# A change to a kernel

A Trainium2 kernel in raw Bass. Each change is traced through the code before it is run; then its result is given, and at the end why.

## The inputs

From the reference program:

~~~python
kernel_name = 'mk_vit_tower_cls_d2_tok_img1024_r4_761f64'
~~~

The reference program's inputs, by name, type and shape:

~~~text
x: float32 [16, 3, 96, 96]
cls_tok: float32 [1, 1, 256]
L0_tok_Wp: float32 [768, 256]
L0_tok_bp: float32 [256]
L0_tok_ln1_g: float32 [768]
L0_tok_ln1_b: float32 [768]
L0_tok_ln2_g: float32 [256]
L0_tok_ln2_b: float32 [256]
L0_attn_Wq: float32 [256, 256]
L0_attn_bq: float32 [256]
L0_attn_Wk: float32 [256, 256]
L0_attn_bk: float32 [256]
L0_attn_Wv: float32 [256, 256]
L0_attn_bv: float32 [256]
L0_attn_Wo: float32 [256, 256]
L0_attn_bo: float32 [256]
L0_ffn_centroids: float32 [8, 256]
L0_ffn_ln_g: float32 [8, 256]
L0_ffn_ln_b: float32 [8, 256]
L0_ffn_w1: float32 [8, 1024, 256]
L0_ffn_b1: float32 [8, 1024]
L0_ffn_w2: float32 [8, 256, 1024]
L0_ffn_b2: float32 [8, 256]
L1_attn_w_q: float32 [256, 256]
L1_attn_w_k: float32 [256, 256]
L1_attn_w_v: float32 [256, 256]
L1_attn_w_o: float32 [256, 256]
L1_ffn_router_w: float32 [256, 8]
L1_ffn_router_b: float32 [8]
L1_ffn_w1: float32 [8, 256, 2048]
L1_ffn_w2: float32 [8, 1024, 256]
~~~

## The kernel

This version passes the check below. Parts that the changes do not touch are left out, as marked.

~~~python
from contextlib import ExitStack
import numpy as np
import concourse.bass as bass
from concourse import mybir
P = 128
IMAGES, CHANNELS, SIDE, PATCH = 16, 3, 96, 16
GRID = SIDE // PATCH
SEQ = GRID * GRID + 1
TOKENS = IMAGES * SEQ
TILES = -(-TOKENS // P)
ROWS = TILES * P
D = 256
# ... lines 13 to 15 left out
HEADS, HD = 16, 16
PAIRS = IMAGES // 2
PW = 2 * SEQ
HALF = TOKENS // 2
QPAD = 64
EXPERTS, FF = 8, 1024
# ... lines 22 to 25 left out
EARLY1, RING1 = 2, 4
STATIC = EXPERTS - 2
WIN = P
SPILLS = (TOKENS - 1) // WIN
LAST_BLOCK = STATIC + 1 + SPILLS
# ... lines 31 to 36 stand in the diff
HALF_EVEN = 12582912.0
F32 = mybir.dt.float32
BF16 = mybir.dt.bfloat16
I32 = mybir.dt.int32
ALU = mybir.AluOpType
ACT = mybir.ActivationFunctionType
AX = mybir.AxisListType
def constant_columns():
# ... lines 45 to 47 left out
    angle = np.outer(np.arange(SEQ, dtype=np.float32), inv_freq.astype(np.float32))
# ... lines 49 to 51 left out
    causal = np.where(np.arange(SEQ)[None, :] > q[:, None], NEG, 0.0)
    valid = (token < TOKENS)
    image = np.where(valid, token // SEQ, -1)
    is_patch = valid & (token % SEQ != 0)
# ... lines 56 to 84 left out
    for name, table in tables.items():
# ... lines 86 to 91 left out
def vit_tower(nc, xp, cls_ln2b, Wp, ln1, bp, ln2_g, const, const_rows, wa0, ba0, wo0, bo0, cent, w1_0, w2_0, par_0, b2_0,
              wa1, router, router_b, w1_1, w2_1, out):
    with ExitStack() as ctx:
        def sb(name, shape, dt=F32):
            return ctx.enter_context(nc.sbuf_tensor(name, shape, dt))
        def sem(name):
            return ctx.enter_context(nc.semaphore(name))
# ... lines 99 to 102 left out
        def table(name, rows=P):
            a, b = CONST_AT[name]
            return cst[0:rows, a:b]
        cst_rows = sb("cst_rows", CONST_ROWS.shape)
        image_of, patch_row = cst_rows[:, 0:ROWS], cst_rows[0:2, ROWS:2 * ROWS]
        ident = table("ident")
        identb = sb("identb", [P, P], BF16)
        causal_b = sb("causal_b", [P, 8 * SEQ], BF16)
# ... lines 111 to 115 left out
        wide = late[:, TILES * PD:TILES * PD + IMAGES * D]
        rest = late[:, TILES * PD + IMAGES * D:]
        patchT = wide[:, 0:PC * ROWS].rearrange("p (t c n) -> p t c n", c=PC, n=P)
        vD = wide[0:PW].rearrange("p (i d) -> p i d", d=D)
        wp_s = sb("wp_s", [P, PC, D])
        ln1_s = sb("ln1_s", [P, 2, PC])
# ... lines 122 to 128 stand in the diff
        wa0_s = sb("wa0_s", [P, DC, 3, D])
        ba0_s = sb("ba0_s", [P, 3, DC])
        wo0_s = sb("wo0_s", [P, DC, D])
        bo0_s = sb("bo0_s", [P, D])
        cent_s = sb("cent_s", [P, DC, EXPERTS])
# ... lines 134 to 142 left out
        vT = xd_z[:].rearrange("p a t d -> p (a t d)")[:, 0:DC * IMAGES * 2 * SEQ].rearrange(
            "p (c i o k) -> p c i o k", c=DC, i=IMAGES, o=2)
# ... lines 145 to 148 left out
        mv3 = sb("mv3", [P, 3, TILES, 2])
        veps3 = sb("veps3", [P, 3, TILES])
        rstd3 = sb("rstd3", [P, 3, TILES])
        stats = sb("stats", [P, TILES, 3, 6])
        mv = sb("mv", [P, TILES, 2])
        veps_both = sb("veps_both", [P, 2, TILES])
        rstd_both = sb("rstd_both", [P, 2, TILES])
        shift_both = sb("shift_both", [P, 2, TILES])
        veps, rstd = veps_both[:, 0], rstd_both[:, 0]
        wraw = sb("wraw", [P, 2 * EXPERTS])
# ... lines 159 to 164 stand in the diff
        inv_s = sb("inv_s", [P, TILES])
        act_s = sb("act_s", [P, TILES])
        spread = sb("spread", [P, TILES, P])
        invT = sb("invT", [P, ROWS])
# ... lines 169 to 177 left out
        kM = rest[:, 2 * 8 * P + 4 * D:2 * 8 * P + 4 * D + 16 * DC * SEQ].rearrange("p (b c j a k) -> p b c j a k", b=2, c=DC, j=2, a=4)
        sc = sb("sc", [P, 2, 2, 8 * SEQ])
        prob = sb("prob", [P, 2, HEADS, SEQ])
# ... lines 181 to 184 left out
        lmax = sb("lmax", [P, TILES])
        lexp = sb("lexp", [P, TILES, EXPERTS])
        gate = sb("gate", [P, TILES])
        r1 = sb("r1", [P, TILES, EXPERTS + 1])
# ... lines 189 to 195 stand in the diff
        winexp = sb("winexp", [P, SPILLS + 3])
        winexp_i = sb("winexp_i", [P, SPILLS + 5], I32)
        slot_f = sb("slot_f", [P, TILES])
        slot_i = sb("slot_i", [P, TILES], I32)
# ... lines 200 to 216 left out
        psum = ctx.enter_context(nc.psum_tensor("psum", [P, 8, 512], F32))
        block = None
        S = {}
        def s(name):
            if name not in S:
                S[name] = sem(name)
            return S[name]
        class Chain:
# ... lines 225 to 230 left out
            def post(self, ins):
                ins.then_inc(self.sem, 1)
                self.n += 1
                return self.n
            def until(self, ticket):
                self.eng.wait_ge(self.sem, ticket)
# ... lines 237 to 245 left out
        def loads(sp):
# ... lines 247 to 253 left out
            for dst, src in ((bp_s, bp), (ln2g_s, ln2_g)):
                sp.dma_start(dst[:], src.rearrange("(a d) -> a d", a=1).to_broadcast([P, D])).then_inc(s("in_bias"), 16)
# ... lines 256 to 260 left out
            sp.dma_start(bo0_s[:], bo0.rearrange("(a d) -> a d", a=1).to_broadcast([P, D])).then_inc(s("in_attn0"), 16)
            sp.dma_start(cent_s[:], cent[:]).then_inc(s("in_moe0"), 16)
            sp.dma_start(par_s[:, 0:EXPERTS, :], par_0.rearrange("e p n -> p e n")).then_inc(s("in_moe0"), 16)
            sp.dma_start(b2_last, b2_0[EXPERTS - 1:EXPERTS, :].to_broadcast([P, D])).then_inc(s("in_moe0"), 16)
            sp.dma_start(wa1_s[:], wa1[:]).then_inc(s("in_attn1"), 16)
            sp.dma_start(router_s[:], router[:]).then_inc(s("in_moe1"), 16)
            sp.dma_start(routerb_s[:], router_b.rearrange("(a d) -> a d", a=1).to_broadcast([P, EXPERTS])).then_inc(s("in_moe1"), 16)
# ... lines 268 to 270 left out
        def zeros_sync(sp):
            sp.wait_ge(s("zeros"), 1)
            for slots in (slots_in, slots_out):
                sp.dma_start(slots[:, :].rearrange("(w p) d -> p w d", p=P),
                             zero[:].rearrange("p (o d) -> p o d", o=1).to_broadcast([P, SLOTS // P, D])).then_inc(s("slots_zeroed"), 16)
        ZEROED = 32
        def norm_for_experts(dve, do, layer, add):
            counted = {}
            for i in range(1 - layer, TILES + 2):
                if i < TILES:
                    add(i).then_inc(s("h_added"), 1)
# ... lines 282 to 284 left out
                if i >= 2:
                    do.until(counted[i - 2])
                    last = do.post(nc.vector.bn_aggr(mv[:, i - 2, :], stats[:, i - 2, 0:1, :]))
            do.until(last)
            if layer == 0:
                nc.vector.tensor_scalar(veps_both[:, 1], mv[:, :, 1], 1.0 + EPS, EPS * EPS, ALU.mult, ALU.add).then_inc(s("veps_ready"), 1)
            nc.vector.tensor_scalar(veps[:], mv[:, :, 1], EPS, None, ALU.add).then_inc(s("veps_ready"), 1)
        def shifts_vector(dve, kind, eps_done):
            dve.wait_ge(s("rstd_ready"), eps_done)
            nc.vector.scalar_tensor_tensor(out=shift_both[:, kind], in0=rstd_both[:, kind], scalar=-1.0, in1=mv[:, :, 0],
                                           op0=ALU.mult, op1=ALU.mult).then_inc(s("shift_ready"), 1)
        ON_SCALAR = 3
        def rows_vector(layer):
            kind, dst = (1, xd) if layer == 0 else (0, x)
            for i in range(ON_SCALAR, TILES):
                nc.vector.tensor_scalar(dst[:, i, :], h[:, i, :], mv[:, i, 0:1], rstd_both[:, kind, i:i + 1],
                                        ALU.subtract, ALU.mult).then_inc(s("rows_normed"), 1)
        def rows_scalar(act, layer):
            kind, dst = (1, xd) if layer == 0 else (0, x)
            act.wait_ge(s("shift_ready"), 1 + 2 * layer)
            for i in range(ON_SCALAR):
# ... lines 306 to 319 stand in the diff
            do(nc.vector.memset(qW[:], 0.0))
            do(nc.vector.memset(r1[:], 0.5))
            do(nc.vector.memset(hot[:], 0.0))
            def centred(i):
                return sc[:, i % 2, 0, 0:D]
            def mean_of(kind, i):
                return mv3[:, POWERS_OF[kind], i, 0:1]
            def rstd_of(kind, i):
                return rstd3[:, POWERS_OF[kind], i:i + 1]
            def statistics(kind, i, src, groups=1):
                width = src.shape[-1] // groups
                for g in range(groups):
                    counted = do.post(nc.vector.bn_stats(stats[:, i, g, :], src[:, g * width:(g + 1) * width]))
                do.until(counted)
# ... lines 334 to 339 stand in the diff
                if stage == "patch":
                    dve.wait_ge(s(f"in_patch{i}"), 16)
                    statistics("patch", i, patches[:, i, :], groups=3)
                elif stage == "patch_norm":
                    power_done("patch", i)
                    if i == TILES - 1:
                        dve.wait_ge(s("patch_sum"), 2)
                        mean = patch_mean[:, 0:1]
                    else:
                        mean = mean_of("patch", i)
                    nc.vector.tensor_scalar(patches[:, i, :], patches[:, i, :], mean, rstd_of("patch", i),
                                            ALU.subtract, ALU.mult).then_inc(s("patch_normed"), 1)
                elif stage == "y":
# ... lines 353 to 355 left out
                    nc.vector.tensor_tensor(x[:, i, :], y_bank(i), bp_s[:], ALU.add).then_inc(s("y_read"), 1)
                    dve.wait_ge(s("y_read"), i + 1)
                    statistics("y", i, x[:, i, :])
                elif stage == "h":
                    power_done("y", i)
                    do(nc.vector.tensor_tensor(rstd_of("y", i), rstd_of("y", i), table("is_patch")[:, i:i + 1], ALU.mult))
                    do(nc.vector.scalar_tensor_tensor(out=centred(i), in0=x[:, i, :], scalar=mean_of("y", i), in1=ln2g_s[:],
                                                      op0=ALU.subtract, op1=ALU.mult))
                    dve.wait_ge(s("cls_ps"), i + 1)
                    nc.vector.scalar_tensor_tensor(out=h[:, i, :], in0=centred(i), scalar=rstd_of("y", i), in1=row_bank(i),
# ... lines 366 to 375 stand in the diff
                                            ALU.subtract, ALU.mult).then_inc(s("x_normed"), 1)
        def residual_bias_vector(dve, do):
            dve.wait_ge(s("in_attn0"), 64)
            dve.wait_ge(s("in_const"), 32)
            dve.wait_ge(s("x_normed"), TILES - EMBED_ON_SCALAR)
            dve.wait_ge(s("x_scaled"), EMBED_ON_SCALAR)
            for i in range(TILES):
                last = do.post(nc.vector.tensor_tensor(h[:, i, :], h[:, i, :], bo0_s[:], ALU.add))
            do.until(last)
            nc.vector.tensor_copy(last_rows[:], table("last_slot")).then_inc(s("last_rows"), 1)
# ... lines 386 to 390 left out
        def embed_gpsimd(pool):
            pool.wait_ge(s("in_first"), 16)
            measured = 0
            for kind, i in EMBED_POWERS:
                k = POWERS_OF[kind]
                if (kind, i) == ("patch", TILES - 1):
                    pool.wait_ge(s("patch_var"), 1)
                    nc.gpsimd.tensor_scalar(veps3[:, k, i:i + 1], patch_var[:], EPS, None, ALU.add).then_inc(s("pool_own"), 1)
                    pool.wait_ge(s("pool_own"), 1)
                else:
                    measured += 1
                    pool.wait_ge(s("veps_ready"), measured)
                nc.gpsimd.tensor_tensor(rstd3[:, k, i:i + 1], veps3[:, k, i:i + 1], table("minus_half")[:, 0:1],
                                        ALU.pow).then_inc(s("rstd_ready"), 1)
        def two_banks(c):
            b = 2 * (c % 2)
            return psum[:, b:b + 2, :].rearrange("p b n -> p (b n)")[:, 0:ROWS]
        def row_bank(i):
            return psum[:, 5 + (i + 1) // 2, (i + 1) % 2 * D:(i + 1) % 2 * D + D]
# ... lines 410 to 416 stand in the diff
            return psum[:, 2 + g % 3, c % TURN * P:(c % TURN + 1) * P]
        def embed_scalar(act, do):
            junk = prob[:].rearrange("p b n k -> p (b n k)")[:, 0:PD]
            def gain_turned(i):
                for c in range(PC):
                    if c % TURN == 0:
                        act.wait_ge(s("patchT_ps"), (i * PC + c) // TURN + 1)
                    nc.scalar.activation(patchT[:, i, c, :], turned_part(i, c), ACT.Identity, bias=ln1_s[:, 1, c:c + 1],
                                         scale=ln1_s[:, 0, c:c + 1]).then_inc(s("patchT"), 1)
            def measure(i):
                act.wait_ge(s(f"in_patch{i}"), 16)
                do(nc.scalar.activation(junk, patches[:, i, :], ACT.Copy, accum_out=patch_sum[:]))
                nc.scalar.activation(patch_mean[:, 0:1], patch_sum[:], ACT.Copy, scale=1.0 / PD).then_inc(s("patch_sum"), 1)
                nc.scalar.activation(patch_mean[:, 1:2], patch_sum[:], ACT.Copy, scale=-float(PD) ** -1.5).then_inc(s("patch_sum"), 1)
                act.wait_ge(s("patch_sum"), 2)
                nc.scalar.activation(junk, patches[:, i, :], ACT.Square, bias=patch_mean[:, 1:2], scale=float(PD) ** -0.5,
                                     accum_out=patch_var[:]).then_inc(s("patch_var"), 1)
            act.wait_ge(s("zeros"), 1)
            nc.scalar.activation(patch_mean[:, 0:1], zero[:, 0:1], ACT.Identity)
# ... lines 436 to 438 left out
            nc.scalar.activation(identb[:], ident, ACT.Copy)
            gain_turned(1)
            measure(TILES - 1)
            for i in range(2, TILES):
                gain_turned(i)
                if i == 3:
# ... lines 445 to 452 stand in the diff
            nc.scalar.activation(ones_b[:], table("ones"), ACT.Copy)
            nc.scalar.activation(causal_b[:], table("causal"), ACT.Copy).then_inc(s("identb_ready"), 1)
        def turned_bank(i):
            return 2 + i if i < 3 else 10 - i
        def turn_embedded_tensor(pe, i):
            if i < EMBED_ON_SCALAR:
                pe.wait_ge(s("x_scaled"), i + 1)
            else:
                pe.wait_ge(s("x_normed"), i + 1 - EMBED_ON_SCALAR)
            for c in range(DC):
                last = nc.tensor.transpose(bank(turned_bank(i))[:, c * P:(c + 1) * P], x[:, i, c * P:(c + 1) * P], ident)
            last.then_inc(s("turned_ps"), 1)
        def turn_embedded_scalar(act, i):
            act.wait_ge(s("turned_ps"), i + 1)
            nc.scalar.activation(xT[:, :, i * P:(i + 1) * P], bank(turned_bank(i))[:, 0:DC * P].rearrange("p (c n) -> p c n", n=P),
                                 ACT.Copy).then_inc(s("turned"), 1)
        def embed_tensor(pe):
            def embed(i, first, end):
                if i >= 2 and first == 0:
                    pe.wait_ge(s("y_read"), i - 1)
# ... lines 473 to 499 left out
            for i in range(TILES):
                embed(i, 0, TURN)
                if i + 1 < TILES:
                    turn(i + 1)
# ... lines 504 to 511 stand in the diff
                last = nc.tensor.transpose(psum[:, i, c * P:(c + 1) * P], h[:, i, c * P:(c + 1) * P], ident)
            last.then_inc(s("turned_ps"), 1)
        def turn_scalar(act, dst, turned):
            for i in range(TILES):
                act.wait_ge(s("turned_ps"), turned * TILES + i + 1)
                nc.scalar.activation(dst[:, :, i * P:(i + 1) * P], psum[:, i, 0:DC * P].rearrange("p (c n) -> p c n", n=P),
                                     ACT.Copy).then_inc(s("turned"), 1)
        swapped = patches[:].rearrange("p t d -> p (t d)")[:, 2 * DC * ROWS:2 * DC * ROWS + 4 * HALF].rearrange("p (s n) -> p s n", n=HALF)
        def bank(b, parts=P):
            return psum[0:parts, b, :]
        def keep_warm(pe, b, count):
            for _ in range(count):
                nc.tensor.matmul(bank(b)[:, 0:8 * SEQ], identb[:], causal_b[:], start=True, stop=True)
        def attention(layer):
# ... lines 526 to 530 left out
            Q, K, V = 0, 1, 2
            halves = range(2)
            values = [("v", V, c, half) for half in halves for c in range(DC)]
# ... lines 534 to 536 left out
            if layer == 0:
                units = values[0:2] + queries_keys(0) + by_key[0:4] + values[2:4] + by_key[4:8] + queries_keys(1)
            else:
                units = values + queries_keys(0) + by_key + queries_keys(1)
            banks = 6 if layer == 0 else 8
            def read_count(upto, kind):
                return sum(unit[0] == kind for unit in units[:upto + 1])
            def unit_psum(n, parts=P):
                return psum[0:parts, unit_bank(n), :]
# ... lines 546 to 548 left out
            def project_tensor(pe, first=0, end=len(units)):
                for n in range(first, end):
                    unit = units[n]
                    if n >= banks and (layer == 1 or n < LATE + 2):
                        kind = units[n - banks][0]
                        pe.wait_ge(s(f"{kind}_read" + L), read_count(n - banks, kind))
# ... lines 555 to 562 stand in the diff
                        turn_embedded_tensor(pe, 4)
                    if layer == 0 and n == 10:
                        pe.wait_ge(s("turned"), TILES)
                    if unit[0] == "t":
                        p = unit[1]
# ... lines 568 to 579 left out
            def values_twice(c, half):
                return vT[:, c, half * IMAGES // 2:(half + 1) * IMAGES // 2, :, :]
# ... lines 582 to 614 left out
            def add_gpsimd(pool, half):
                for n in range(4 * half, 4 * half + 4):
                    pool.wait_ge(s("products"), n + 1)
                    nc.gpsimd.tensor_tensor(rotated_part(n), rotated_part(n), swapped[:, n % 4, :], ALU.add).then_inc(s("rotated"), 1)
# ... lines 619 to 622 left out
            def project_scalar(act):
                for n, unit in enumerate(units):
# ... lines 625 to 627 left out
                    if unit[0] == "v" and layer == 0:
                        _, g, c, half = unit
                        act.wait_ge(s("unit" + L), n + 1)
                        nc.scalar.activation(values_twice(c, half), twice(unit_psum(n)[:, 0:HALF]), ACT.Identity,
                                             bias=ba0_s[:, V, c:c + 1]).then_inc(s("v_read" + L), 1)
                    if unit[0] == "qk" and layer == 0:
                        _, g, c, half = unit
                        act.wait_ge(s("unit" + L), n + 1)
                        nc.scalar.activation(rotated_part(turns.index(unit)), unit_psum(n)[:, 0:HALF], ACT.Identity,
                                             bias=ba0_s[:, g, c:c + 1]).then_inc(s("qk_read" + L), 1)
                    if unit[0] == "t":
                        p = unit[1]
                        act.wait_ge(s("unit" + L), n + 1)
                        nc.scalar.activation(vD[:, 2 * p:2 * p + 2, :], unit_psum(n, PW).rearrange("p (j d) -> p j d", d=D),
                                             ACT.Copy).then_inc(s("t_read" + L), 1)
# ... lines 643 to 687 left out
            def tensor(pe):
                if layer == 0:
                    project_tensor(pe, 0, LATE + 2)
                    pe.wait_ge(s("t_read" + L), PAIRS)
                    pe.wait_ge(s("identb_ready"), 1)
# ... lines 693 to 697 left out
                for kind in ("qk", "t", "v"):
                    pe.wait_ge(s(f"{kind}_read" + L), read_count(len(units), kind))
# ... lines 700 to 736 left out
            def softmax_vector(dve, p, buf):
                heads = lambda a: a.rearrange("p r (n k) -> p r n k", k=SEQ)
                dve.wait_ge(s("sc_ps"), done + p + 1)
                nc.vector.reduce_max(smax[:, buf], heads(scores_psum(buf)), AX.X).then_inc(s("smax"), 1)
# ... lines 741 to 743 left out
                nc.vector.tensor_tensor(heads(sc[:, buf]), heads(scores_psum(buf)),
                                        smax[:, buf].rearrange("p r (n o) -> p r n o", o=1).to_broadcast([P, 2, 8, SEQ]),
                                        ALU.subtract).then_inc(s("sc_read"), 1)
            def output_vector(dve, p, buf):
                dve.wait_ge(s("o_ps"), done + p + 1)
                nc.vector.reciprocal(srec[:], bank(6 + buf)[:, DC * PW:2 * DC * PW]).then_inc(s("srec"), 1)
                dve.wait_ge(s("srec"), done + p + 1)
                dst = oT[:, :, bass.ds(p * PW, PW)]
                raw = bank(6 + buf)[:, 0:DC * PW].rearrange("p (c n) -> p c n", n=PW)
# ... lines 753 to 759 left out
            def vector(dve, do, first_tiles):
                if layer == 0:
                    rotate_vector(dve, 0)
                    residual_bias_vector(dve, do)
                else:
                    project_vector(dve)
                for p in range(2):
# ... lines 767 to 774 stand in the diff
                        p = u * 2 + b
                        softmax_vector(dve, p, b)
                        output_vector(dve, p - 2, b)
                first_tiles()
# ... lines 779 to 782 left out
            def spread_gpsimd(pool, p, buf):
                if not early(p):
                    pool.wait_ge(s("sc_ps"), done + p - 1)
                pair = lambda a: a[:, :, bass.ds(p * PW, PW)].rearrange("p c (j k) -> p c j k", k=SEQ)
                nc.gpsimd.tensor_copy(qW[:, buf, :, :, 0:SEQ], pair(qr))
                for c in range(DC):
                    last = nc.gpsimd.tensor_tensor(
                        kM[:, buf, c, :, :, :],
                        kr[:, c, bass.ds(p * PW, PW)].rearrange("p (j o k) -> p j o k", o=1, k=SEQ).to_broadcast([P, 2, 4, SEQ]),
                        table("head4").rearrange("p (o a u) -> p o a u", o=1, u=1).to_broadcast([P, 2, 4, SEQ]), ALU.mult)
# ... lines 793 to 805 left out
            def mask_values_scalar(act, p, buf):
                act.wait_ge(s("o_read"), read + p - 1)
                of_heads = lambda a, odd: a.rearrange("p j (n a d) -> p (j n) a d", a=2, d=HD)[:, :, odd, :]
                for odd in range(2):
                    last = nc.scalar.activation(of_heads(vM[:, buf], odd), of_heads(vD[:, bass.ds(p * 2, 2), :], odd), ACT.Copy,
                                                scale=table("head2", PW)[:, odd * HD:odd * HD + 1])
                last.then_inc(s("vM_ready"), 1)
            def scalar(act):
                def step(p, buf):
# ... lines 815 to 817 left out
                    nc.scalar.activation(prob[:, buf].rearrange("p n k -> p (n k)"), sc[:, buf].rearrange("p r n -> p (r n)"), ACT.Exp,
                                         scale=SCALE if layer == 0 else qk_scale[:, 0:1]).then_inc(s("exp"), 1)
# ... lines 820 to 826 left out
                    nc.scalar.activation(pT[:, buf], psum[0:PW, 4:6, :].rearrange("p b (g n) -> p (b g) n", n=P),
                                         ACT.Copy).then_inc(s("pT_ready"), 1)
# ... lines 829 to 840 left out
        def moe(layer):
# ... lines 842 to 860 left out
            def tail_windows(engine, body):
                engine.wait_ge(s("table"), 1 + layer)
# ... lines 863 to 890 left out
            def route_vector(dve, do):
# ... lines 892 to 901 left out
                else:
# ... lines 903 to 906 left out
                    nc.vector.tensor_tensor(lexp[:], lg[:], per_row(lmax[:]), ALU.subtract).then_inc(s("gate_in"), 1)
                mark = r1[:, :, 0:EXPERTS]
                do(nc.vector.tensor_tensor(mark, ranked, per_row(lmax[:]), ALU.is_equal))
                do(nc.vector.tensor_tensor(mark, mark, table("first").rearrange("p (t e) -> p t e", e=EXPERTS), ALU.mult))
# ... lines 911 to 913 left out
                picked = hot[:, 0:TILES, :]
                nc.vector.tensor_tensor(picked, mark, per_row(rsmall[:]), ALU.is_equal).then_inc(s("hot"), 1)
                rows_vector(layer)
                if layer == 0:
                    shifts_vector(dve, 0, NORMS + 2)
                    nc.vector.tensor_tensor(gate[:], lmax[:], rstd[:], ALU.mult).then_inc(s("gate_in"), 1)
# ... lines 920 to 947 left out
            def tables_vector(dve, do):
# ... lines 949 to 964 left out
                dve.sem_inc(s("table"), 1)
# ... lines 966 to 972 left out
            def route_scalar(act):
                rows_scalar(act, layer)
                if layer == 0:
                    act.wait_ge(s("shift_ready"), 2)
                    for i in range(TILES):
                        nc.scalar.activation(x[:, i, :], h[:, i, :], ACT.Identity, bias=shift_both[:, 0, i:i + 1],
                                             scale=rstd_both[:, 0, i:i + 1]).then_inc(s("skip_normed"), 1)
                act.wait_ge(s("gate_in"), 1 + layer)
                if layer == 0:
                    nc.scalar.activation(gate[:], gate[:], ACT.Exp, scale=-1.0).then_inc(s("gate_exp"), 1)
                else:
                    nc.scalar.activation(lexp[:], lexp[:], ACT.Exp).then_inc(s("gate_exp"), 1)
            def dispatch_gpsimd(pool):
# ... lines 986 to 1002 left out
                nc.gpsimd.tensor_tensor(stored[:], table("ones")[0:1, 0:1], table("ones")[0:1, 0:1], ALU.mult).then_inc(s("all_stored"), 1)
# ... lines 1004 to 1017 left out
            def load_b2(sp, e, b):
                if layer == 0:
                    sp.dma_start(b2_s[:, b, :], b2_0[bass.ds(e, 1), :].to_broadcast([P, D])).then_inc(s(f"b2_in{b}"), 16)
            def weights_sync(sp):
# ... lines 1022 to 1029 left out
                sp.dma_start(slot_of_token, slot_row.rearrange("p t -> (p t)").rearrange("(a n) -> a n", a=1).to_broadcast([P, ROWS])).then_inc(s("row_in"), 16)
# ... lines 1031 to 1054 left out
                sp.wait_ge(s("table"), 1 + layer)
# ... lines 1056 to 1065 left out
            def expert_tensor(pe):
# ... lines 1067 to 1137 left out
                for i in range(TILES):
                    nc.tensor.matmul(bank(1 + i)[:, 0:D], in_last[:, i * P:(i + 1) * P], zw_last[:], start=True, stop=True).then_inc(s("y_moe"), 1)
            def expert_vector(dve, do):
# ... lines 1141 to 1158 left out
                def rows_back(b, done, stored_count, b2_count):
# ... lines 1160 to 1162 left out
                    if layer == 0:
                        dve.wait_ge(s(f"b2_in{b}"), b2_count)
                        nc.vector.tensor_tensor(zw[:, b, :], bank(5 + b)[:, 0:D], b2_s[:, b, :], ALU.add).then_inc(s("z_ready" + L), 1)
                    else:
                        nc.vector.tensor_copy(zw[:, b, :], bank(5 + b)[:, 0:D]).then_inc(s("z_ready" + L), 1)
# ... lines 1168 to 1170 left out
                for e in range(STATIC):
# ... lines 1172 to 1191 left out
                    if e == 2:
                        dve.wait_ge(s("row_in"), 16 + 16 * layer)
                        nc.vector.tensor_scalar(in_last[:].rearrange("k (t p) -> k t p", p=P), slot_of_token.rearrange("k (p t) -> k t p", t=TILES), table("last_slot"), None, ALU.is_equal).then_inc(s("in_last"), 1)
# ... lines 1195 to 1211 left out
                if layer == 0:
                    dve.wait_ge(s("in_moe0"), 48)
                    nc.vector.tensor_tensor(zw_last[:], bank(0)[:, 0:D], b2_last, ALU.add).then_inc(s("z_last"), 1)
                else:
                    nc.vector.tensor_copy(zw_last[:], bank(0)[:, 0:D]).then_inc(s("z_last"), 1)
# ... lines 1217 to 1255 left out
        def weight_means_vector(dve):
            dve.wait_ge(s("columns_ps"), 2 * DC)
            nc.vector.tensor_copy(wraw[:], bank(7)[:, 484:500]).then_inc(s("wraw"), 1)
        def weight_scales_vector(dve, do):
            dve.wait_ge(s("wraw"), 1)
            do(nc.vector.tensor_scalar(wbar[:], wraw[:].rearrange("p (a e) -> p a e", e=EXPERTS), -1.0 / D, None, ALU.mult))
            for a, columns in enumerate((cent_s, router_s)):
                nc.vector.tensor_tensor(columns[:], columns[:], wbar[:, a:a + 1, :].to_broadcast([P, DC, EXPERTS]),
                                        ALU.add).then_inc(s("centred"), 1)
# ... lines 1265 to 1268 left out
        def quant_weights_vector(dve, do, part):
            for g in range(4):
                if part == 0:
                    step = do.post(nc.vector.tensor_scalar(wa1_s[:, :, g, :], wa1_s[:, :, g, :], wscale[:, g:g + 1], HALF_EVEN, ALU.mult, ALU.add))
                elif part == 1:
                    step = do.post(nc.vector.tensor_scalar(wa1_s[:, :, g, :], wa1_s[:, :, g, :], HALF_EVEN, 1.0, ALU.subtract, ALU.min))
                else:
                    step = do.post(nc.vector.tensor_scalar(wq1_s[:, :, g, :], wa1_s[:, :, g, :], -1.0, None, ALU.max))
            do.until(step)
            if part == 2:
                dve.sem_inc(s("wq1_ready"), 1)
        def quant_weights_tensor(pe):
            pe.wait_ge(s("in_moe0"), 48)
            pe.wait_ge(s("in_moe1"), 32)
            for a, columns in enumerate((cent_s, router_s)):
                for c in range(DC):
# ... lines 1285 to 1300 stand in the diff
            inverted = do.post(nc.vector.reciprocal(act_s[:], amax[:]))
            do.post(nc.vector.tensor_scalar(inv_s[:], amax[:], 1.0 / 127.0, None, ALU.mult))
            do.until(inverted)
            return nc.vector.scalar_tensor_tensor(out=act_s[:], in0=act_s[:], scalar=top, in1=scale, op0=ALU.mult, op1=ALU.mult)
        def on_scalar(i):
            return i in (1, 3)
        def round_vector(dve, do, tag, scaled):
            made = {}
            def first(i):
                if i < TILES and not on_scalar(i):
                    made[i] = do.post(scaled(i))
            first(0)
            first(2)
            for i in range(TILES):
                if on_scalar(i):
                    dve.wait_ge(s("scaled" + tag), i // 2 + 1)
                else:
                    do.until(made[i])
                nc.vector.tensor_scalar(xqb[:, i, :], z[:, i, :], HALF_EVEN, HALF_EVEN, ALU.add, ALU.subtract).then_inc(s("xq" + tag), 1)
                if i == 1:
                    first(4)
        def quant_rows_vector(dve, do, add):
            made, counted = {}, {}
            for i in range(TILES + 2):
                if i < TILES:
                    made[i] = do.post(add(i))
                if 1 <= i <= TILES:
                    do.until(made[i - 1])
                    counted[i - 1] = do.post(nc.vector.bn_stats(stats[:, i - 1, 0, :], h[:, i - 1, :]))
                if i >= 2:
                    do.until(counted[i - 2])
                    nc.vector.bn_aggr(mv[:, i - 2, :], stats[:, i - 2, 0:1, :]).then_inc(s("row_mean"), 1)
            dve.wait_ge(s("row_mean"), TILES)
            nc.vector.tensor_scalar(veps[:], mv[:, :, 1], EPS, None, ALU.add).then_inc(s("veps_ready"), 1)
            dve.wait_ge(s("veps_ready"), NORMS_VECTOR + 3)
            do(nc.vector.reciprocal(stat2[:, :, 0], veps[:]))
            nc.vector.tensor_tensor(stat2[:, :, 1], stat2[:, :, 0], mv[:, :, 1], ALU.mult).then_inc(s("stat_x1"), 1)
            for i in range(TILES):
# ... lines 1339 to 1348 stand in the diff
            round_vector(dve, do, "_x1", lambda i: nc.vector.tensor_scalar(z[:, i, :], x[:, i, :], act_s[:, i:i + 1], None, ALU.mult))
        def out_statistics(dve, do, tiles):
            for i in tiles:
                dve.wait_ge(s("finished_a1"), i + 1)
                counted = do.post(nc.vector.bn_stats(stats[:, i, 0, :], tile_bank(i)))
                if i < 2:
                    do.post(nc.vector.tensor_reduce(high[:, i:i + 1], tile_bank(i), AX.X, ALU.max))
            return counted
        def quant_out_vector(dve, do):
            counted = out_statistics(dve, do, range(2, TILES))
# ... lines 1359 to 1387 stand in the diff
                                                                          ALU.subtract, ALU.mult))
        def quant_tensor(pe, tag):
# ... lines 1390 to 1406 stand in the diff
                    last = nc.tensor.transpose(inv_banks[:, i * P:(i + 1) * P], spread[:, i, :], ident)
                last.then_inc(s("invT_ps"), 1)
            for i in range(TILES):
                pe.wait_ge(s("xq" + tag), i + 1)
                if tag == "_o1" and i == 3:
                    pe.wait_ge(s("xqT" + tag), 1)
                if tag == "_o1" and i == 4:
# ... lines 1414 to 1417 left out
                if tag == "_x1" and i == 2:
                    spread_rows()
        inv_banks = psum[:, 6:8, :].rearrange("p b n -> p (b n)")[:, 0:ROWS]
        def turned_bf16(tag, i):
            return psum[:, i if tag == "_x1" else 5 + i % 3, :].bitcast(BF16)[:, 0:DC * P]
        VECTOR_TURNS = {"_x1": (1, 3), "_o1": (3,)}
# ... lines 1424 to 1427 left out
        def centre_rows_scalar(act):
            for i in range(TILES):
                act.wait_ge(s("row_mean"), i + 1)
                nc.scalar.activation(x[:, i, :], h[:, i, :], ACT.Identity, bias=mv[:, i, 0:1], scale=-1.0).then_inc(s("centred_rows"), 1)
        def quant_scalar(act, tag):
# ... lines 1433 to 1438 left out
            def channel_major(i):
                act.wait_ge(s("xqT_ps" + tag), i + 1)
                nc.scalar.activation(xTb[:, :, i * P:(i + 1) * P], turned_bf16(tag, i).rearrange("p (c n) -> p c n", n=P),
                                     ACT.Copy).then_inc(s("xqT" + tag), 1)
            act.wait_ge(s("gain" + tag), 1)
            scaled(1)
            if tag == "_x1":
                nc.scalar.activation(spread[:], inv_s[:].rearrange("p (t o) -> p t o", o=1).to_broadcast([P, TILES, P]),
                                     ACT.Copy).then_inc(s("spread"), 1)
# ... lines 1448 to 1451 left out
            if tag == "_x1":
                act.wait_ge(s("invT_ps"), 1)
                nc.scalar.activation(invT[:], inv_banks, ACT.Copy).then_inc(s("invT_ready"), 1)
# ... lines 1455 to 1469 left out
        @block.gpsimd
        def _(pool):
            powers = [0]
            def power(kind=0):
# ... lines 1474 to 1479 stand in the diff
            clear_last_gpsimd(pool)
            power(1)
# ... lines 1482 to 1490 stand in the diff
        def _(act):
            do = Chain(act, "act_own")
            loads_scalar(act)
            embed_scalar(act, do)
# ... lines 1495 to 1501 left out
            quant_scalar(act, "_x1")
            attn1[3](act)
            quant_scalar(act, "_o1")
# ... lines 1505 to 1508 left out
        def _(pe):
# ... lines 1510 to 1514 left out
            quant_tensor(pe, "_x1")
            pe.wait_ge(s("wq1_ready"), 1)
            pe.wait_ge(s("xqT_x1"), TILES - len(VECTOR_TURNS["_x1"]))
            pe.wait_ge(s("xqT_vector"), len(VECTOR_TURNS["_x1"]))
            attn1[0](pe)
            quant_tensor(pe, "_o1")
            for i in range(TILES):
                if i == 3:
                    pe.wait_ge(s("xqT_vector"), len(VECTOR_TURNS["_x1"]) + 1)
# ... lines 1524 to 1531 left out
        def _(dve):
# ... lines 1533 to 1562 left out
            for i in range(TILES):
                dve.wait_ge(s("y_moe"), TILES + i + 1)
                nc.vector.scalar_tensor_tensor(out=h[:, i, :], in0=bank(1 + i)[:, 0:D], scalar=gate[:, i:i + 1], in1=h[:, i, :],
                                               op0=ALU.mult, op1=ALU.add).then_inc(s("out_ready"), 1)
# ... lines 1567 to 1618 left out
~~~

## The check

Each version is built for the chip and then run in the instruction-level simulator with its race detector on. The run must end, and the outputs must be finite and agree with the reference within bounds. A version can fail by a data race, a semaphore race, a deadlock, NaN or inf, wrong values, a read of memory that it has not written, or a refusal by the build. The simulator fills memory that was never written with NaN and refuses most reads of bytes that still belong to an earlier tile.

## Change 1, to the kernel above

~~~diff
--- before.py
+++ after.py
@@ -31,6 +31,7 @@
 DUMP = (LAST_BLOCK + 1) * WIN
 SLOTS = DUMP + 2 * P
 EPS = 1e-5
+EMBED_ON_SCALAR = 3
 SCALE = HD ** -0.5
 NEG = -1e30
 WARM_MATMULS = 16
@@ -122,7 +123,7 @@
         patch_sum = sb("patch_sum", [P, 1])
         patch_mean = sb("patch_mean", [P, 2])
         patch_var = sb("patch_var", [P, 1])
-        shift3 = sb("shift3", [P, TILES])
+        shift3 = sb("shift3", [P, EMBED_ON_SCALAR, 2])
         bp_s = sb("bp_s", [P, D])
         ln2g_s = sb("ln2g_s", [P, D])
         cls_s = sb("cls_s", [2, D])
@@ -159,6 +160,8 @@
         wbar = sb("wbar", [P, 2, EXPERTS])
         stat2 = sb("stat2", [P, TILES, 3])
         tokstat = sb("tokstat", [P, TILES, 2])
+        img = sb("img", [IMAGES, 3])
+        img_step = sb("img_step", [IMAGES, 2])
         amax = sb("amax", [P, TILES])
         high = sb("high", [P, TILES])
         low = sb("low", [P, TILES])
@@ -189,7 +192,7 @@
         rsmall = sb("rsmall", [P, TILES])
         hot = sb("hot", [P, TILES + 1, EXPERTS], BF16)
         rank = sb("rank", [P, TILES, EXPERTS])
-        cmp = sb("cmp", [P, 2 * TILES * IMAGES])
+        cmp = sb("cmp", [P, EXPERTS * (SPILLS + EXPERTS)])
         nwin = sb("nwin", [P, EXPERTS])
         wend = sb("wend", [P, EXPERTS])
         wbeg = sb("wbeg", [P, EXPERTS])
@@ -306,14 +309,13 @@
                 nc.scalar.activation(dst[:, i, :], h[:, i, :], ACT.Identity, bias=shift_both[:, kind, i:i + 1],
                                      scale=rstd_both[:, kind, i:i + 1]).then_inc(s("rows_normed"), 1)
         EMBED_STAGES = [("patch", 0), ("patch_norm", 0), ("patch", 1), ("patch_norm", 1), ("patch", 2), ("patch", 3), ("patch_norm", 2), ("y", 0),
-                        ("patch_norm", 3), ("h", 0), ("y", 1), ("shift", 0), ("patch_norm", 4), ("h", 1), ("y", 2), ("shift", 1), ("h", 2),
-                        ("y", 3), ("shift", 2), ("h", 3), ("y", 4), ("h", 4), ("x", 3), ("x", 4)]
+                        ("patch_norm", 3), ("h", 0), ("y", 1), ("patch_norm", 4), ("h", 1), ("y", 2), ("h", 2),
+                        ("y", 3), ("h", 3), ("y", 4), ("h", 4), ("x", 3), ("x", 4)]
         EMBED_POWERS = [("patch", 0), ("patch", 1), ("patch", 2), ("patch", 3), ("y", 0), ("h", 0), ("patch", 4), ("y", 1), ("h", 1), ("y", 2),
                         ("h", 2), ("y", 3), ("h", 3), ("y", 4), ("h", 4)]
         POWERS_OF = {"patch": 0, "y": 1, "h": 2}
         NORMS = 3 * TILES
         NORMS_VECTOR = 3 * TILES - 1
-        EMBED_ON_SCALAR = 3
         def embed_vector(dve, do):
             nc.vector.memset(zero[:], 0.0).then_inc(s("zeros"), 1)
             do(nc.vector.memset(oT[:], 0.0))
@@ -334,6 +336,8 @@
                 do(nc.vector.bn_aggr(mv3[:, POWERS_OF[kind], i, :], stats[:, i, 0:groups, :]))
                 nc.vector.tensor_scalar(veps3[:, POWERS_OF[kind], i:i + 1], mv3[:, POWERS_OF[kind], i, 1:2], EPS, None,
                                         ALU.add).then_inc(s("veps_ready"), 1)
+                if kind == "h" and i < EMBED_ON_SCALAR:
+                    nc.vector.tensor_scalar(shift3[:, i, 0:1], mv3[:, POWERS_OF[kind], i, 0:1], -1.0, None, ALU.mult).then_inc(s("shift3_ready"), 1)
             def power_done(kind, i):
                 dve.wait_ge(s("rstd_ready"), EMBED_POWERS.index((kind, i)) + 1)
             for stage, i in EMBED_STAGES:
@@ -366,10 +370,6 @@
                                                    op0=ALU.mult, op1=ALU.add).then_inc(s("h_made"), 1)
                     dve.wait_ge(s("h_made"), i + 1)
                     statistics("h", i, h[:, i, :])
-                elif stage == "shift":
-                    power_done("h", i)
-                    nc.vector.scalar_tensor_tensor(out=shift3[:, i:i + 1], in0=rstd_of("h", i), scalar=-1.0, in1=mean_of("h", i),
-                                                   op0=ALU.mult, op1=ALU.mult).then_inc(s("shift3_ready"), 1)
                 else:
                     power_done("h", i)
                     nc.vector.tensor_scalar(x[:, i, :], h[:, i, :], mean_of("h", i), rstd_of("h", i),
@@ -410,7 +410,7 @@
         def tile_bank(i):
             return psum[:, i, 0:D]
         def y_bank(i):
-            return psum[:, i % 2, 0:D]
+            return psum[:, 5 if i == TILES - 1 else i % 2, 0:D]
         TURN = PC // 2
         def turned_part(i, c):
             g = (i * PC + c) // TURN
@@ -445,8 +445,10 @@
                     constants_scalar(act)
             for i in range(EMBED_ON_SCALAR):
                 act.wait_ge(s("shift3_ready"), i + 1)
-                nc.scalar.activation(x[:, i, :], h[:, i, :], ACT.Identity, bias=shift3[:, i:i + 1],
-                                     scale=rstd3[:, POWERS_OF["h"], i:i + 1]).then_inc(s("x_scaled"), 1)
+                act.wait_ge(s("rstd_ready"), EMBED_POWERS.index(("h", i)) + 1)
+                rstd_i = rstd3[:, POWERS_OF["h"], i:i + 1]
+                do(nc.scalar.activation(shift3[:, i, 1:2], rstd_i, ACT.Copy, scale=shift3[:, i, 0:1]))
+                nc.scalar.activation(x[:, i, :], h[:, i, :], ACT.Identity, bias=shift3[:, i, 1:2], scale=rstd_i).then_inc(s("x_scaled"), 1)
         def constants_scalar(act):
             act.wait_ge(s("in_const"), 32)
             nc.scalar.activation(earlier_b[:], table("earlier"), ACT.Copy)
@@ -504,8 +506,10 @@
                 embed(i, TURN, PC)
                 if i == 1:
                     row_constants(4)
+            pe.wait_ge(s("identb_ready"), 1)
             for i in range(EMBED_ON_SCALAR):
                 turn_embedded_tensor(pe, i)
+                keep_warm(pe, 0, (0, 6, 3)[i])
         def turn_tensor(pe, i, layer):
             pe.wait_ge(s("h_added"), layer * TILES + i + 1)
             for c in range(DC):
@@ -555,8 +559,9 @@
                     if layer == 1 and n == 6:
                         pe.wait_ge(s("invT_ready"), 1)
                     if layer == 0 and n == 0:
-                        pe.wait_ge(s("y_read"), TILES)
                         pe.wait_ge(s("turned"), 3)
+                    if layer == 0 and n in (1, 5):
+                        pe.wait_ge(s("y_read"), 4 + n // 5)
                     if layer == 0 and n == 6:
                         pe.wait_ge(s("h_made"), TILES)
                         turn_embedded_tensor(pe, 3)
@@ -767,8 +772,8 @@
                     softmax_vector(dve, p, p)
                     nc.vector.memset(srec[:, 0:1], 0.0).then_inc(s("o_read"), 1)
                 if layer == 0:
+                    weight_means_vector(dve)
                     rotate_vector(dve, 1)
-                    weight_means_vector(dve)
                 dve.wait_ge(s("o_read"), read)
                 with dve.Fori(1, PAIRS // 2) as u:
                     for b in range(2):
@@ -1285,16 +1290,9 @@
                     nc.tensor.matmul(bank(7)[:, 484 + a * EXPERTS:484 + (a + 1) * EXPERTS], table("ones"), columns[:, c, :],
                                      start=(c == 0), stop=(c == DC - 1)).then_inc(s("columns_ps"), 1)
         def image_sums(kinds):
-            return bank(7)[:, 0:kinds * IMAGES].rearrange("p (a m) -> p a m", m=IMAGES)
-        def of_tokens_vector(dve, do, tag, kinds, into):
-            dve.wait_ge(s("img_ps" + tag), 1)
-            picked = cmp[:, 0:TILES * kinds * IMAGES].rearrange("p (t a m) -> p t a m", a=kinds, m=IMAGES)
-            own = table("of_image").rearrange("p (t m) -> p t m", m=IMAGES)
-            for a in range(kinds):
-                last = do.post(nc.vector.tensor_tensor(picked[:, :, a, :], own, image_sums(kinds)[:, a:a + 1, :].to_broadcast([P, TILES, IMAGES]),
-                                                       ALU.mult))
-            do.until(last)
-            do(nc.vector.reduce_sum(into, picked, AX.X))
+            return bank(7)[0:IMAGES, 0:kinds]
+        def image_values(kinds):
+            return bank(7)[:, IMAGES:IMAGES + TILES * kinds].rearrange("p (t a) -> p t a", a=kinds)
         def gains_vector(dve, do, top, scale):
             do(nc.vector.tensor_tensor(amax[:], high[:], scale, ALU.mult))
             do(nc.vector.tensor_scalar(amax[:], amax[:], 1e-5, None, ALU.max))
@@ -1339,10 +1337,10 @@
                 dve.wait_ge(s("centred_rows"), i + 1)
                 extremes = do.post(nc.vector.tensor_reduce(high[:, i:i + 1], x[:, i, :], AX.X, ALU.max, apply_absolute_value=True))
                 if i == 1:
-                    of_tokens_vector(dve, do, "_x1", 1, tokstat[:, :, 0:1])
-                    nc.vector.tensor_scalar(veps_both[:, 1], tokstat[:, :, 0], 1.0 / SEQ, EPS, ALU.mult, ALU.add).then_inc(s("veps_ready"), 1)
-            dve.wait_ge(s("rstd_ready"), NORMS + 4)
-            do(nc.vector.tensor_tensor(tokstat[:, :, 1], rstd[:], rstd_both[:, 1], ALU.mult))
+                    dve.wait_ge(s("img_ps"), 1)
+                    nc.vector.tensor_scalar(img_step[:, 0:1], image_sums(1), 1.0 / SEQ, EPS, ALU.mult, ALU.add).then_inc(s("veps_ready"), 1)
+            dve.wait_ge(s("img_back"), 1)
+            do(nc.vector.tensor_tensor(tokstat[:, :, 1], image_values(1)[:, :, 0], rstd[:], ALU.mult))
             do.until(extremes)
             gains_vector(dve, do, -127.0, tokstat[:, :, 1]).then_inc(s("gain_x1"), 1)
             dve.wait_ge(s("gain_x1"), 1)
@@ -1359,29 +1357,30 @@
             for i in range(TILES):
                 if i >= 2:
                     do.until(counted - TILES + 1 + i)
-                last = nc.vector.bn_aggr(mv[:, i, :], stats[:, i, 0:1, :])
-            last.then_inc(s("stat_o1"), 1)
-            dve.wait_ge(s("stat_o1"), 1)
-            do(nc.vector.tensor_tensor(stat2[:, :, 1], mv[:, :, 0], mv[:, :, 0], ALU.mult))
-            nc.vector.tensor_tensor(stat2[:, :, 1], stat2[:, :, 1], mv[:, :, 1], ALU.add).then_inc(s("stat_o1"), 1)
+                last = do.post(nc.vector.bn_aggr(stat2[:, i, 1:3], stats[:, i, 0:1, :]))
+            do.until(last)
+            nc.vector.tensor_tensor(stat2[:, :, 0], stat2[:, :, 1], stat2[:, :, 1], ALU.mult).then_inc(s("stat_o1"), 1)
             extreme = lambda into, i, op: do.post(nc.vector.tensor_reduce(into[:, i:i + 1], tile_bank(i), AX.X, op))
             for i in range(2, TILES):
                 extreme(high, i, ALU.max)
             for i in range(TILES):
                 extremes = extreme(low, i, ALU.min)
-                if i == 3:
-                    of_tokens_vector(dve, do, "_o1", 2, tokstat[:])
-                    do(nc.vector.tensor_scalar(tokstat[:], tokstat[:], 1.0 / SEQ, None, ALU.mult))
-                    do(nc.vector.tensor_tensor(stat2[:, :, 0], tokstat[:, :, 0], tokstat[:, :, 0], ALU.mult))
-                    do(nc.vector.tensor_tensor(stat2[:, :, 0], tokstat[:, :, 1], stat2[:, :, 0], ALU.subtract))
-                    nc.vector.tensor_scalar(veps[:], stat2[:, :, 0], 0.0, EPS, ALU.max, ALU.add).then_inc(s("veps_ready"), 1)
+                if i == 0:
+                    square, mean, var = img[:, 0:1], img[:, 1:2], img[:, 2:3]
+                    dve.wait_ge(s("img_ps"), 2)
+                    do(nc.vector.tensor_scalar(img[:], image_sums(3), 1.0 / SEQ, None, ALU.mult))
+                    do(nc.vector.scalar_tensor_tensor(out=img_step[:, 0:1], in0=mean, scalar=mean, in1=var, op0=ALU.mult, op1=ALU.subtract))
+                    do(nc.vector.scalar_tensor_tensor(out=img_step[:, 1:2], in0=img_step[:, 0:1], scalar=EPS, in1=square,
+                                                      op0=ALU.subtract, op1=ALU.subtract))
+                    nc.vector.tensor_scalar(img_step[:, 0:1], img_step[:, 1:2], -1.0, EPS, ALU.mult, ALU.max).then_inc(s("veps_ready"), 1)
+            dve.wait_ge(s("img_back"), 2)
+            do(nc.vector.tensor_copy(tokstat[:], image_values(2)))
             do.until(extremes)
             mean = tokstat[:, :, 0]
             do.post(nc.vector.tensor_tensor(high[:], high[:], mean, ALU.subtract))
             do(nc.vector.tensor_tensor(low[:], mean, low[:], ALU.subtract))
             do(nc.vector.tensor_tensor(high[:], high[:], low[:], ALU.max))
-            dve.wait_ge(s("rstd_ready"), NORMS + 5)
-            do(gains_vector(dve, do, 127.0, rstd[:]))
+            do(gains_vector(dve, do, 127.0, tokstat[:, :, 1]))
             nc.vector.scalar_tensor_tensor(out=shift_both[:, 0], in0=mean, scalar=-1.0, in1=act_s[:], op0=ALU.mult,
                                            op1=ALU.mult).then_inc(s("gain_o1"), 1)
             round_vector(dve, do, "_o1", lambda i: nc.vector.tensor_scalar(z[:, i, :], tile_bank(i), tokstat[:, i, 0:1], act_s[:, i:i + 1],
@@ -1390,17 +1389,19 @@
             if tag == "_x1":
                 pe.wait_ge(s("z_back3"), 16)
             keep_warm(pe, 6, 28 if tag == "_x1" else 12)
-            if tag == "_x1":
-                pe.wait_ge(s("stat" + tag), 1)
-            statistics = [stat2[:, :, 1]] if tag == "_x1" else [mv[:, :, 0], stat2[:, :, 1]]
-            for a, values in enumerate(statistics):
-                if tag == "_o1":
-                    pe.wait_ge(s("stat" + tag), a + 1)
-                for i in range(TILES):
-                    last = nc.tensor.matmul(image_sums(2)[:, a, :], values[:, i:i + 1].to_broadcast([P, P]),
-                                            table("of_image")[:, i * IMAGES:(i + 1) * IMAGES], start=(i == 0), stop=(i == TILES - 1))
-            last.then_inc(s("img_ps" + tag), 1)
-            keep_warm(pe, 6, 28 if tag == "_x1" else 37)
+            kinds, first, spread_first = (1, 1, 2) if tag == "_x1" else (3, 0, 1)
+            pe.wait_ge(s("stat" + tag), 1)
+            for i in range(TILES):
+                last = nc.tensor.matmul(image_sums(kinds), table("of_image")[:, i * IMAGES:(i + 1) * IMAGES], stat2[:, i, first:first + kinds],
+                                        start=(i == 0), stop=(i == TILES - 1))
+            last.then_inc(s("img_ps"), 1)
+            keep_warm(pe, 6, 9 if tag == "_x1" else 14)
+            pe.wait_ge(s("rstd_ready"), NORMS + (4 if tag == "_x1" else 5))
+            for i in range(TILES):
+                last = nc.tensor.matmul(image_values(3 - spread_first)[:, i, :], image_of[:, i * P:(i + 1) * P], img[:, spread_first:3],
+                                        start=True, stop=True)
+            last.then_inc(s("img_back"), 1)
+            keep_warm(pe, 6, 14 if tag == "_x1" else 18)
             def spread_rows():
                 pe.wait_ge(s("spread"), 1)
                 for i in range(TILES):
@@ -1474,6 +1475,10 @@
                 pool.wait_ge(s("veps_ready"), NORMS_VECTOR + powers[0] + 1)
                 nc.gpsimd.tensor_tensor(rstd_both[:, kind], veps_both[:, kind], table("minus_half"), ALU.pow).then_inc(s("rstd_ready"), 1)
                 powers[0] += 1
+            def image_power():
+                pool.wait_ge(s("veps_ready"), powers[0] + 1)
+                nc.gpsimd.tensor_tensor(img[:, 2:3], img_step[:, 0:1], table("minus_half", IMAGES)[:, 0:1], ALU.pow).then_inc(s("rstd_ready"), 1)
+                powers[0] += 1
             embed_gpsimd(pool)
             pool.wait_ge(s("in_const"), 32)
             attn0[2](pool)
@@ -1482,9 +1487,9 @@
             power()
             moe0[3](pool)
             power()
-            power(1)
+            image_power()
             attn1[2](pool)
-            power()
+            image_power()
             power()
             moe1[3](pool)
         @block.scalar
~~~

### Trace

1. The hunks in diff order.
- `EMBED_ON_SCALAR` becomes a module constant. `shift3` becomes [P,3,2]. `img` [16,3] and `img_step` [16,2] are new, and `cmp` is resized.
- The "shift" stages go. `statistics("h", i)` now writes `-mean` into `shift3[:, i, 0:1]`.
- `y_bank(4)` moves to bank 5.
- Scalar waits `rstd_ready` and forms `shift3[:, i, 1:2]`.
- PE waits `identb_ready` and adds `keep_warm` on bank 0. The `y_read` waits move to units 1 and 5.
- `weight_means_vector` moves ahead of `rotate_vector(1)`.
- Image statistics become bank 7 sums on 16 partitions. They are spread back through `img` and `image_of`, using `img_ps` and `img_back`.
- On the pool queue, `image_power()` replaces `power(1)` and one `power()`.

2. Embedding shift. For i=0, `do(bn_aggr)` finishes before `shift3[:, 0, 0:1]` is written, and `shift3_ready` goes to 1. Scalar waits for 1, then for `rstd_ready` 6 (index 5 of `EMBED_POWERS`). For i=1 the target is 9 and for i=2 it is 11. The product goes through `do(...)`, so the following ACTIVATE sees its bias. The removed `power_done("h", i)` was needed by the old product, and stage "x" keeps its own. The order of powers is unchanged.

3. Does `y_bank(4)` in bank 5 collide with `row_bank(0)`? `row_bank(0)` is bank 5, columns 256:512, and y(4) uses 0:256. Before embed(4), PE waits `y_read` >= 3. On the vector queue the stages run h0, y1, h1, y2, and h0 is followed by `dve.wait_ge(s("h_made"), 1)`. The bank 5 read has therefore completed before `y_read` reaches 3.

4. Bank 0 under `keep_warm(pe, 0, ...)`. Its last y tile is y2, read at `y_read` 3, which PE already holds. `identb_ready` comes from `constants_scalar`, run at i == 3 after `gain_turned(3)`. That is fed by an earlier `turn(3)` on PE, so no cycle shows. Unit 1 waits `y_read` 4 + 0 = 4 (y3, bank 1), and unit 5 waits 5 (y4, bank 5). `unit_bank` is left out, but with six banks and these waits the mapping fits.

5. Can `weight_means_vector` before `rotate_vector(1)` deadlock? It waits `columns_ps` 2*DC. Where `quant_weights_tensor` is called is left out, so this stays open.

6. Counts for the pool powers. The embed gives `veps_ready` = 14 (`NORMS_VECTOR`) and `rstd_ready` = 15. `norm_for_experts(layer 0)` adds two, reaching 16. `quant_rows_vector` adds one on `veps[:]`, reaching 17. Its own `veps_ready` wait is `NORMS_VECTOR + 3` = 17, which agrees. On the pool queue, `power(1)` waits 15, `power()` waits 16 and `power()` waits 17. Then `powers[0]` = 3 and `rstd_ready` = 18.

7. Now `image_power()`. Its wait is `pool.wait_ge(s("veps_ready"), powers[0] + 1)`, which is 4. `power` has `NORMS_VECTOR + powers[0] + 1`, and here that would be 18. Is anything left to hold the pool? The semaphore is already at least 17, so 4 passes at once. The next instruction reads `img_step[:, 0:1]`.

8. Who writes `img_step` before that? The only writer in this phase is `tensor_scalar(img_step[:, 0:1], image_sums(1), ...)`, whose completion makes `veps_ready` 18. It comes after `img_ps` 1, hence after `stat_x1`, the PE warm matmuls, five sum matmuls and two `centred_rows` waits. The pool read needs only 17. Does the vector queue wait for the pool before this write? Before it come `veps_ready` 17, `centred_rows` and `img_ps`, and no `rstd_ready` wait is printed between 17 and the write. So the read and the write of the same 16 partitions have no order either way. `img_step` is a fresh `sb` allocation, so in the simulator the early read meets NaN-filled bytes.

9. Consequences. PE waits `rstd_ready` >= `NORMS + 4` = 19, which the premature power supplies. PE may then write `image_values(1)` (bank 7, columns 16:21, all quadrants) while vector still reads `image_sums(1)` in bank 7, quadrant 0. That wait was the only thing separating the two. The Trainium skill's PSUM page states that two engines on one bank and quadrant collide even at disjoint columns.

10. The second `image_power` has `powers[0]` = 4 and waits 5, again long met. It is queued after attn1's pool work. The vector write of `img_step` for `_o1` signals 19, and the pool does not wait for it. `img[:]` is also rewritten by vector (`image_sums(3)` into all three columns) against the pool's write of column 2, unordered. The following plain `power()` has `powers[0]` = 5 and waits 14 + 6 = 20, which is consistent.

11. Remaining operands. `table("minus_half", IMAGES)[:, 0:1]` has 16 partitions like `img`. `image_sums(3)` ends at column 3 and `image_values(2)` covers 16:26, so they are disjoint within one bank. Bias and scale operands are [P,1]. The two-PSUM-input rule is respected: `image_values(1)` is multiplied by `rstd` in SBUF. `bn_aggr` into `stat2[:, i, 1:3]` has width 2, and column 0 holds the square, so the three kinds match `square, mean, var`.

12. Forecast. The wait in `image_power` is 14 too low, so the pool's read of `img_step` is unordered with the vector's write whatever the timing. The bank 7 exchange and the `img` column follow the same fault. The same early read would also fetch unwritten NaN bytes, which could be reported as a never-written read or as NaN. The missing order holds on every schedule, so a data race ranks first.

Verdict before the run: it fails with a data race (chance of passing: 3 in 100).

### Result

The version failed with a data race.

~~~text
RaceCondition: Single-core race (core 0)
WRITE(img_step) without proper synchronization with prior op READ(img_step) which is Pool instruction #76, but this WRITE is only synchronized with Pool instructions through #69.
Prior Instruction I-765 :  PL TensorTensor wait:S[veps_ready]>=4 out=[dt.float32@img_set+2:[[3, 16], [1, 1]]] in=[dt.float32@img_step_set:[[2, 16], [1, 1]], dt.float32@cst_set+128:[[1368, 16], [1, 1]]] op=AluOpType.pow  update:S[rstd_ready]++1
Current Instruction I-4958 : DVE TensorScalarPtr wait:S[img_ps]>=1 out=[dt.float32@img_step_set:[[2, 16], [1, 1]]] in=[dt.float32@psum_set+3584:[[4096, 16], [1, 1]], 0.02702702702702703, 0.00001] op0=AluOpType.mult reverse0=False op1=AluOpType.add reverse1=False apply_transpose=False is_tensor_scalar_addr=False is_scalar_tensor_tensor=False is_tensor_tensor_scan=False negate_second_output=False  update:S[veps_ready]++1
~~~

## Trying a fix

Steps 7 and 8 found it: `wait:S[veps_ready]>=4` on I-765 is `powers[0] + 1` with `powers[0]` = 3, so its `img_step` read is unordered with the I-4958 write. The repair must supply the `NORMS_VECTOR` base of 14, making the targets 18 and 19.

~~~diff
--- before.py
+++ after.py
@@ -1477,5 +1477,5 @@
                 powers[0] += 1
             def image_power():
-                pool.wait_ge(s("veps_ready"), powers[0] + 1)
+                pool.wait_ge(s("veps_ready"), NORMS_VECTOR + powers[0] + 1)
                 nc.gpsimd.tensor_tensor(img[:, 2:3], img_step[:, 0:1], table("minus_half", IMAGES)[:, 0:1], ALU.pow).then_inc(s("rstd_ready"), 1)
                 powers[0] += 1
~~~

The pool now reads `img_step` after increments 18 and 19, which its writers post. `rstd_ready` 19 and 20 then order the PE write of `image_values` after the vector read of `image_sums`, and `img_back` 1 orders the later rewrites of `img` and `img_step`. The vector queue needs no pool result before either post, so no cycle shows. The remaining risk is a fault behind left-out lines, such as `unit_bank`, the uses of `cmp` or the place of `quant_weights_tensor`. Chance of passing: 88 in 100.

The patched version passed the check.

The pass confirms the missing base as the fault and cures it: both pool reads now follow their writes, with no more order than needed. The forecast's "needs no pool result before either post" is too broad: both posts come after the `power_done` waits of the embedding, and post 19 comes also after `dve.wait_ge(s("img_back"), 1)`, which rests on `rstd_ready` 19. The first `image_power` supplies it, so no cycle arises. Nothing of the change is given up; the patched version was not run on a chip.

## Why change 1 failed

The deciding rule comes from the code: where no other wait orders the two, a wait on a cumulative semaphore puts a read after its producer only if it is for at least the count that this producer brings about. Before the change, `power(1)` stood at this place and carried `NORMS_VECTOR` in its wait, so it waited for the 18 that the write of `veps_both[:, 1]` made.

A chip would be harmed too (not run). Engines are ordered only by semaphores, so the power could be taken of bytes not yet computed, and PE's `rstd_ready` wait for 19 could be met early.

The trace in hindsight. The forecast before the run was right, and steps 6 to 8 decided it; they hold.

Step 9's bank 7 collision and step 10's second early power did not show, since the run stopped at the first race. The patched version has none of these: its waits for 18 and 19 order the pool's reads after the vector's writes, and PE's wait then follows the read of `image_sums`.

Step 5 and the `unit_bank` mapping in step 4 rested on left-out lines. The pass shows no deadlock or conflict there in the simulator, and settles nothing for a chip.

To carry over. When a new helper waits on a semaphore that earlier phases already count up, work out the count at its first call and check that the wait, offset included, is for at least the value that its own producer brings, and for none that can only be reached after the wait itself has passed.
